# A change to a kernel

A Trainium2 kernel in raw Bass. Each change is traced through the code before it is run; then its result is given, and at the end why.

## The inputs

The reference program's inputs, by name, type and shape:

~~~text
x: float32 [6250, 128]
src: int32 [106250]
dst: int32 [106250]
edge_attr_128: float32 [106250, 128]
L0_gnn_phm_rule: float32 [4, 4, 4]
L0_gnn_W: float32 [4, 32, 32]
L0_gnn_bias: float32 [128]
L0_gnn_beta: float32 []
L1_gnn_W: float32 [128, 128]
L1_gnn_a: float32 [64]
~~~

## The kernel

This version passes the check below. Parts that the changes do not touch are left out, as marked.

~~~python
import concourse.bass as bass
from concourse import mybir
from contextlib import ExitStack
F32 = mybir.dt.float32
BF16 = mybir.dt.bfloat16
I32 = mybir.dt.int32
ALU = mybir.AluOpType
ACT = mybir.ActivationFunctionType
P = 128
def sweep(eng, count, unroll, stages, reach=2, until=None):
    def static_step(s):
        for lag, stage in stages:
# ... lines 13 to 18 left out
    with eng.Fori(first, turns) as i:
# ... lines 20 to 24 left out
def straight(count, stages):
    for s in range(count + max(lag for lag, _ in stages)):
        for lag, stage in stages:
            if 0 <= s - lag < count:
                stage(s - lag)
def apart(eng):
    eng.nop(nofuse=True)
def later(item, n):
    return not isinstance(item, int) or item >= n
def gnn_kernel(nc, x_in, src_in, dst_in, ea_in, rule_in, w0_in, bias_in, beta_in, w1_in, a_in, out):
    N, D = x_in.shape
    E = src_in.shape[0]
    PH = rule_in.shape[0]
    DB = D // PH
    HD = a_in.shape[0] // 2
    H = D // HD
    GB = 4
    GE = GB * P
    RING = 8
    NG = -(-E // (GE * RING)) * RING
    NB = NG * GB
    CT = -(-NB // P)
    FULL = E // P
    NT = -(-N // P)
    LAST = N - (NT - 1) * P
    NBAT = -(-NT // GB)
# ... lines 51 to 56 left out
    HALF = RING // 2
# ... lines 58 to 60 left out
    WGT = 4
    HRING = 4
    assert NT % GB == 1 and (NBAT - 1) % WXB == 0 and WGT == WXB and NG % RING == 0
    ctx = ExitStack()
    with ctx:
        def sb(name, shape, dt=F32):
            return ctx.enter_context(nc.sbuf_tensor(name, shape, dt))
        def sem(name):
            return ctx.enter_context(nc.semaphore(name))
        def sems(name, n):
            return [sem(f"{name}{i}") for i in range(n)]
        h_dram = nc.dram_tensor("h_dram", [N, D], F32, kind="Internal").ap()
        wx_dram = nc.dram_tensor("wx_dram", [N + WIN, TW], F32, kind="Internal").ap()
# ... lines 74 to 89 left out
        rule_rep = sb("rule_rep", [P, PH, PH])
        w0_rep = sb("w0_rep", [P, PH, DB])
        phm = sb("phm", [P, PH, DB])
        phm_term = sb("phm_term", [P, PH, DB])
# ... lines 94 to 97 left out
        flag_b = sb("flag_b", [P, CT, P], BF16)
        blk_f = sb("blk_f", [P, CT, 3])
        blk_pair = sb("blk_pair", [P, 2, CT])
        blk_i = sb("blk_i", [2 * CT, P], I32)
        blk_row = sb("blk_row", [1, 2, CT * P], I32)
        packed = sb("packed", [1, CT * P // GB], I32)
        part = sb("part", [1, CT * P // GB], I32)
        meta = sb("meta", [P, CT * P // GB, 2 * GB], I32)
        nodes = sb("nodes", [P, NT, D])
# ... lines 107 to 109 left out
        stats = sb("stats", [P, NT, 6])
        mean_2 = sb("mean_2", [P, NT])
        spread_v = sb("spread_v", [P, NT])
        newton = sb("newton", [P, NT])
        norm = sb("norm", [P, 2, NT])
# ... lines 115 to 118 left out
        FIN = 4
# ... lines 120 to 122 left out
        def over(buffer):
            flat = buffer[:, :, :] if len(buffer.shape) == 3 else buffer[:, :, :, :].rearrange("p a b c -> p a (b c)")
            return flat.rearrange("p a b -> p (a b)")[:, 0:CT * P].rearrange("p (t e) -> p t e", e=P)
        acc = sb("acc", [P, 2, N + WIN])
        h_rows = acc[:, 0, 0:NBAT * GE].rearrange("p (b t d) -> p b t d", b=NBAT, d=D)
# ... lines 128 to 132 left out
        diff = sb("diff", [P, 2, GE])
        drop = sb("drop", [P, RING])
        scale = sb("scale", [P, RING])
# ... lines 136 to 146 left out
        dst_i, prev_i, src_i = (over(b).bitcast(I32) for b in (pos, elu_e, fin))
        dst_f, src_f, start_f = (over(b) for b in (aggT, hT, seg_max))
        sums = ctx.enter_context(nc.psum_tensor("sums", [P, 2, 2, WIN], F32))
# ... lines 150 to 159 left out
        LDX = 7
# ... lines 161 to 163 left out
        src_in_sbuf = sem("src_in_sbuf")
        dst_in_sbuf = sem("dst_in_sbuf")
        prev_in_sbuf = sem("prev_in_sbuf")
        weights_in = sem("weights_in")
        x_loaded = sems("x_loaded", LDX)
# ... lines 169 to 173 left out
        src_rows = sem("src_rows")
# ... lines 175 to 180 left out
        blk_T = sem("blk_T")
        flags_made = sem("flags_made")
        blk_made = sem("blk_made")
        flags_stored = sem("flags_stored")
        blk_loaded = sem("blk_loaded")
        a_made = sem("a_made")
        aug_psum = sem("aug_psum")
        aug_ready = sem("aug_ready")
        phm_ready = sem("phm_ready")
        beta_ready = sem("beta_ready")
# ... lines 191 to 200 stand in the diff
        mid_log = sem("mid_log")
        mid_seed = sem("mid_seed")
        mid_near = sem("mid_near")
        mid_lifted = sem("mid_lifted")
        mid_quot = sem("mid_quot")
        mid_agg = sem("mid_agg")
        mid_out = sem("mid_out")
        mid_h = sem("mid_h")
        mid_hT_psum = sem("mid_hT_psum")
        mid_hT = sem("mid_hT")
# ... lines 211 to 245 left out
                multiplied=sem(f"multiplied{k}"),
                summed=sem(f"summed{k}"),
                merged=sem(f"merged{k}"),
                factored=sem(f"factored{k}"),
                acts=sem(f"acts{k}"),
            )
        L0, L1 = layer_sems(0), layer_sems(1)
        TABLE_BANKS = ((0, GB), (GB, CT))
        W_DMA = 3 + 2 * PH + H
        self_res = sem("self_res")
# ... lines 256 to 261 stand in the diff
            eng.tensor_tensor(tiles, tiles, bias_all[:, :].rearrange("p (a d) -> p a d", a=1).to_broadcast([P, t, D]),
                              ALU.add).then_inc(done, 1)
        def extent(b):
            return (1, LAST) if b == NBAT - 1 else (GB, P)
        def last(stage, back, **where):
            g = NG - 1 - back
            stage(g, g % RING, g // RING, **where)
        block = ctx.enter_context(nc.Block())
        def offsets(eng, g):
            word = eng.value_load(packed[0:1, bass.ds(g, 1)], min_val=0, max_val=(WIN - P) * (1 + OFF + OFF * OFF))
            parts = (word % OFF, word // OFF % OFF, word // (OFF * OFF))
            return [0] + [nc.s_assert_within(eng.snap(x), 0, WIN - P, skip_runtime_bounds_check_because=
                                             "9 bits each, made by a min with WIN - P") for x in parts]
        @block.sync
        def _(sp):
            step = (NT - 1) // (LDX - 1)
            for k in range(LDX - 1):
                sp.dma_start(nodes[:, k * step:(k + 1) * step, :],
                             x_in[k * step * P:(k + 1) * step * P, :].rearrange("(t p) d -> p t d", p=P)
                             ).then_inc(x_loaded[k], 16)
            sp.wait_ge(node_pad, 1)
            sp.dma_start(nodes[0:LAST, NT - 1, :], x_in[(NT - 1) * P:N, :]).then_inc(x_loaded[LDX - 1], 16)
            ct = CT - 1
# ... lines 285 to 315 stand in the diff
                    sp.wait_ge(k["onehots"], g - (RING - HALF))
                    apart(sp)
                    if k is L0:
                        for q in range(HRING):
                            sp.wait_ge(k["gathered"][q], 64 * (2 * use - (s < HALF)))
                            apart(sp)
                    else:
                        for q in range(s, s + HALF):
                            sp.wait_ge(k["gathered"][q], 64 * use)
                        apart(sp)
                sp.dma_start(meta_g[:, half, :], meta[:, bass.ds(g, HALF), :]).then_inc(k["listed"][s // HALF], 16)
            def load_flags(g, s, k, rows):
# ... lines 328 to 331 left out
                sp.dma_start(flags[0:rows, s // HALF, :], run.to_broadcast([rows, HALF * GE + 1])
# ... lines 333 to 339 left out
            def load_rows(g, s, use):
                if later(g, RING):
                    sp.wait_ge(L0["multiplied"], g - (RING - 1))
                if isinstance(g, int) and (g + 1) * GE > E:
                    whole = (E - g * GE) // P
                    rest = E - g * GE - whole * P
# ... lines 346 to 349 left out
                    if rest > 0:
                        sp.dma_start(msg[0:rest, s, whole, 0:D], ea_in[E - rest:E, :]).then_inc(L0["loaded"][s], 16)
# ... lines 352 to 364 left out
            sp.dma_start(flag_dram[0:ct * P * P].rearrange("(t c e) -> c t e", c=P, e=P), flag_b[:, 0:ct, :]
                         ).then_inc(flags_stored, 16)
            sp.dma_start(flag_dram[ct * P * P:NB * P + P].rearrange("(c e) -> c e", e=P),
                         flag_b[0:NB - ct * P + 1, ct, :]).then_inc(flags_stored, 16)
# ... lines 369 to 380 left out
            def store_wx(b, u, use):
                sp.wait_ge(mid_wx, b + 1)
                if isinstance(b, int) and b == NBAT - 1:
                    sp.dma_start(wx_dram[b * GE:N, :], msg[0:LAST, u, 0, :]).then_inc(wx_stored[u], 16)
# ... lines 385 to 389 left out
            def load1(g, s, use):
# ... lines 391 to 397 left out
                first = sp.value_load(blk_row[0:1, 1, bass.ds(g * GB, 1)], min_val=0, max_val=N - 1)
# ... lines 399 to 405 left out
            def store_out(b):
                t, r = extent(b)
                sp.wait_ge(fin_out, b + 1)
                if t == 1:
                    sp.dma_start(out[b * GE:N, :], res[0:r, b % FIN, 0:D]).then_inc(out_stored[b % FIN], 16)
# ... lines 411 to 413 left out
            straight(NBAT, [(0, store_out)])
            for u in range(FIN):
                sp.wait_ge(out_stored[u], 16 * ((NBAT - 1 - u) // FIN + 1))
        def loads0(g):
            if (g + 1) * GE <= E:
                return 1
            left = max(E - g * GE, 0)
            return (left >= P) + (left % P > 0)
        @block.gpsimd
        def _(pool):
            pool.memset(dst_i[:, CT - 1, :], NOWHERE).then_inc(pads_in, 1)
            pool.memset(prev_i[:, :, :], NOWHERE).then_inc(pads_in, 1)
            pool.memset(src_i[:, CT - 1, :], 0).then_inc(pads_in, 1)
# ... lines 427 to 445 left out
            pool.affine_select(out=head_mask[:, :], in_=head_mask[:, :], pattern=[[HD, H]], compare_op=ALU.is_ge,
                               fill=0.0, base=HD - 1, channel_multiplier=-1).then_inc(self_pool, 1)
            pool.affine_select(out=head_spread[:, :], in_=head_spread[:, :], pattern=[[-1, D]], compare_op=ALU.is_ge,
                               fill=0.0, base=HD - 1, channel_multiplier=HD).then_inc(self_pool, 1)
            pool.iota(iota_i[:, :], pattern=[[1, P]], base=0, channel_multiplier=0).then_inc(self_pool, 1)
            pool.wait_ge(self_pool, 13)
            pool.tensor_copy(iota_f[:, :], iota_i[:, :]).then_inc(self_pool, 1)
            pool.memset(spare[:, :], 1.0).then_inc(self_pool, 1)
            pool.memset(zero_row[:, :], 0.0).then_inc(self_pool, 1)
# ... lines 455 to 467 stand in the diff
                    pool.wait_ge(first_src, 16)
                    if g == 2:
                        pool.wait_ge(key_out, len(TABLE_BANKS))
                elif s < HALF:
                    pool.wait_ge(L0["listed"][0], 16 * use)
                else:
                    pool.wait_ge(L0["listed"][1], 16 * (use + 1))
                if later(g, HRING):
                    pool.wait_ge(L0["lifted"], g - (HRING - 1))
                apart(pool)
                for b in range(GB):
                    pool.indirect_dma_start(hg[:, s % HRING, b, :], None, h_dram,
# ... lines 480 to 486 stand in the diff
                if b % 2 == 0:
                    add_bias(pool, b, bias_even)
            straight(NBAT, [(0, even_bias)])
            def near0(b):
                w = LAST if b == NBAT - 1 else GE
                seed = ring_h[:, b % HRING, 0:w]
                pool.wait_ge(mid_seed, b + 1)
                if b >= 2:
                    pool.wait_ge(mid_lifted, b - 1)
                pool.tensor_tensor(diff[:, b % 2, 0:w], acc[:, 1, b * GE:b * GE + w], seed, ALU.mult).then_inc(mid_near, 1)
                pool.wait_ge(mid_near, b + 1)
                pool.tensor_tensor(seed, acc[:, 0, b * GE:b * GE + w], seed, ALU.mult).then_inc(mid_quot, 1)
            straight(NBAT, [(0, near0)])
# ... lines 500 to 511 left out
            def residual_sum(b):
                if b % 2:
                    pool.wait_ge(fin_above, b // 2 + 1)
                    tiles = above[:, b % FIN, :].rearrange("p (t d) -> p t d", d=D)
                    pool.tensor_tensor(tiles, tiles, nodes[:, b * GB:(b + 1) * GB, :], ALU.add).then_inc(fin_sum, 1)
            straight(NBAT, [(0, residual_sum)])
        @block.scalar
        def _(act):
            ct = CT - 1
            tail = FULL - ct * P
            def rows(flat, lo, n):
                return flat[lo:lo + n * P].rearrange("(c e) -> c e", e=P)
            def load_list(flat, tile, done):
                act.dma_start(tile[:, 0:ct, :], flat[0:ct * P * P].rearrange("(t c e) -> c t e", c=P, e=P)).then_inc(done, 16)
                act.dma_start(tile[0:tail, ct, :], rows(flat, ct * P * P, tail)).then_inc(done, 16)
                act.dma_start(tile[tail:tail + 1, ct, 0:E - FULL * P],
                              flat[FULL * P:E].rearrange("(a e) -> a e", a=1)).then_inc(done, 16)
# ... lines 529 to 562 stand in the diff
                               ).then_inc(key_out, 1)
            def logs(b):
                if b < RING:
                    return onehot[:, b, :, :].rearrange("p b n -> p (b n)")
                return log_rows[:, (b - RING) * GE:(b - RING + 1) * GE]
            def merge(g, s, use, k, read_out, where=own_sums):
                if not (isinstance(g, int) and g == 0):
                    node = act.value_load(blk_row[0:1, 1, bass.ds(g * GB, 1)], min_val=0, max_val=N - 1)
                act.wait_ge(k["summed"], g + 1)
                if isinstance(g, int) and g == 0:
# ... lines 573 to 579 left out
                act.activation(carried[:, :], acc[:, :, bass.ds(node, 1)].rearrange("p k a -> p (k a)"), ACT.Copy,
                               scale=scale[:, s:s + 1]).then_inc(k["acts"], 1)
                act.wait_ge(k["acts"], g)
                apart(act)
                act.activation(acc[:, 0, bass.ds(node, 1)], where[:, 0, 0:1], ACT.Identity,
                               bias=carried[:, 0:1])
                act.activation(acc[:, 1, bass.ds(node, 1)], where[:, 1, 0:1], ACT.Identity,
                               bias=carried[:, 1:2])
                act.activation(acc[:, :, bass.ds(node + 1, WIN - 1)], where[:, :, 1:WIN], ACT.Copy
                               ).then_inc(k["merged"], 1)
            act.wait_ge(weights_in, 16 * W_DMA)
# ... lines 591 to 597 stand in the diff
                    act.wait_ge(L0["summed"], g - (WGT - 1))
                act.activation(wgt[:, s % WGT, :, :], shift_psum.rearrange("p (b d) -> p b d", b=GB), ACT.Exp)
                if later(g, 1):
                    act.wait_ge(L0["multiplied"], g)
                act.activation(wgt_psum, shift_psum, ACT.Exp).then_inc(L0["weighed"], 1)
                act.wait_ge(L0["dropped"], g + 1)
# ... lines 604 to 610 stand in the diff
                act.wait_ge(L0["gathered"][s % HRING], 64 * (turn + 1))
                if later(g, 1):
                    act.wait_ge(L0["added"], g)
                act.activation(row_psum, ring_h[:, s % HRING, :], ACT.Copy).then_inc(L0["lifted"], 1)
            sweep_edges(act, [(5, merge0), (0, lift0), (3, weigh0)], until=NG - 1)
            last(weigh0, 3)
            last(merge0, 5)
            last(weigh0, 2)
            last(lift0, 0)
            last(merge0, 4)
# ... lines 621 to 631 left out
            def seed0(b):
# ... lines 633 to 636 left out
                act.activation(ring_h[:, b % HRING, 0:w], logs(b)[:, 0:w], ACT.Exp, scale=-1.0).then_inc(mid_seed, 1)
            def lift_near0(b):
# ... lines 639 to 642 left out
                act.activation(bank[b % HRING][:, 0:w], diff[:, b % 2, 0:w], ACT.Copy).then_inc(mid_lifted, 1)
            for b in range(HRING):
                log0(b)
            for b in range(HRING):
                seed0(b)
            for b in range(HRING - 1):
                lift_near0(b)
            for b in range(HRING, NBAT):
                log0(b)
            lift_near0(HRING - 1)
            for b in range(HRING, NBAT):
                seed0(b)
# ... lines 655 to 661 stand in the diff
                for t in range(1 if b == NBAT - 1 else GB):
                    n = b * GB + t
                    ins = act.activation(hn[:, b % 2, t, :], nodes[:, n, :], ACT.Relu,
                                         bias=norm[:, 1, n:n + 1], scale=norm[:, 0, n:n + 1])
                ins.then_inc(mid_h, 1)
            straight(NBAT, [(0, h1)])
            def weigh1(g, s, use):
                act.wait_ge(L1["shifted"], g + 1)
                if later(g, 1):
                    act.wait_ge(L1["multiplied"], g)
# ... lines 672 to 677 left out
                act.activation(scale[:, s:s + 1], bank[3][:, 64 + s:65 + s], ACT.Exp).then_inc(L1["factored"], 1)
# ... lines 679 to 694 left out
            def elu(b):
                t, r = extent(b)
# ... lines 697 to 699 left out
                if b % 2:
                    if b >= FIN:
                        act.wait_ge(fin_out, b - FIN + 1)
                    act.activation(above[0:r, b % FIN, 0:t * D], y, ACT.Relu).then_inc(fin_above, 1)
                act.activation(below, y, ACT.Relu, scale=-1.0).then_inc(fin_neg, 1)
                act.wait_ge(fin_neg, b + 1)
                act.activation(below, below, ACT.Exp, scale=-1.0).then_inc(fin_exp, 1)
            straight(NBAT, [(0, elu)])
        @block.vector
        def _(dve):
            dve.memset(nodes[:, NT - 1, :], 0.0).then_inc(node_pad, 1)
            links = [0]
            def link(ins):
                links[0] += 1
                ins.then_inc(setup_dve, 1)
                dve.wait_ge(setup_dve, links[0])
            def statistics(b):
                apart(dve)
                for t in range(1 if isinstance(b, int) and b == NBAT - 1 else GB):
# ... lines 719 to 731 stand in the diff
                for step in range(3):
# ... lines 733 to 763 stand in the diff
            link(dve.tensor_tensor(start_f[:, :, :], dst_i[:, :, :], prev_i[:, :, :], ALU.not_equal))
            dve.tensor_scalar(flag_b[:, :, :], start_f[:, :, :], -BIG, None, ALU.mult).then_inc(flags_made, 1)
            dve.wait_ge(base_found, 1)
            dve.wait_ge(dst_rows, 1)
            link(dve.tensor_tensor(blk_f[:, :, 0], dst_f[:, :, 0], bank[3][:, GE - CT:GE], ALU.subtract))
            link(dve.tensor_copy(blk_f[:, :, 1], bank[3][:, GE - CT:GE]))
            link(dve.tensor_scalar(blk_pair[:, 0, :], blk_f[:, :, 0], 0.0, float(WIN - P), ALU.max, ALU.min))
            link(dve.tensor_tensor(blk_pair[:, 1, :], blk_pair[:, 0, :], blk_f[:, :, 1], ALU.add))
            dve.tensor_tensor(dst_f[:, :, :], dst_f[:, :, :],
                              blk_pair[:, 1, :].rearrange("p (t a) -> p t a", a=1).to_broadcast([P, CT, P]), ALU.subtract
# ... lines 774 to 785 stand in the diff
            link(dve.tensor_tensor(packed[:, :], packed[:, :], off_b[:, :, 2], ALU.bitwise_or))
            link(dve.tensor_scalar(part[:, :], packed[:, :], 9, None, ALU.logical_shift_left))
            dve.tensor_tensor(packed[:, :], part[:, :], off_b[:, :, 1], ALU.bitwise_or).then_inc(packed_ready, 1)
            dve.wait_ge(weights_in, 16 * W_DMA)
            for n in range(PH):
                left = rule_rep[:, n, :].rearrange("p (j a) -> p j a", a=1).to_broadcast([P, PH, DB])
                right = w0_rep[:, n:n + 1, :].to_broadcast([P, PH, DB])
                link(dve.tensor_tensor((phm if n == 0 else phm_term)[:, :, :], left, right, ALU.mult))
                if n:
                    link(dve.tensor_tensor(phm[:, :, :], phm[:, :, :], phm_term[:, :, :], ALU.add))
            dve.sem_inc(phm_ready, 1)
            dve.tensor_scalar(neg_ident[:, :], ident[:, :], -1.0, None, ALU.mult)
            dve.tensor_scalar(beta_ident[:, :], ident[:, :], beta[:, 0:1], None, ALU.mult).then_inc(beta_ready, 1)
            for j in range(2):
                ins = dve.tensor_scalar(a_heads[:, j * H:(j + 1) * H], head_mask[:, :], a_col[:, j:j + 1], None, ALU.mult)
            ins.then_inc(a_made, 1)
# ... lines 802 to 804 left out
            def one_hot(g, s, use, k):
# ... lines 806 to 809 left out
                for b in range(GB):
                    ins = dve.tensor_scalar(onehot[:, s, b, :], iota_f[:, :], key[:, b:b + 1], None, ALU.is_equal)
                ins.then_inc(k["onehots"], 1)
            def segment_max(g, s, use, k, n, data):
# ... lines 814 to 816 left out
                lo = s % HALF * GE
                flag = flags[0:n, s // HALF, lo:lo + GE + 1]
# ... lines 819 to 824 left out
                dve.tensor_tensor_scan(run, flag[:, 0:GE], data, before, ALU.add, ALU.max
# ... lines 826 to 829 left out
                dve.tensor_tensor_scan(seg_max[0:n, par, ::-1], flag[:, GE:0:-1], run[:, ::-1], -BIG,
                                       ALU.add, ALU.max).then_inc(k["scanned"], 1)
                dve.wait_ge(k["scanned"], 2 * g + 2)
                if not (isinstance(g, int) and g == 0):
                    if later(g, RING):
                        dve.wait_ge(k["factored"], g - (RING - 1))
                    dve.scalar_tensor_tensor(drop[0:n, s:s + 1], run_end, seg_max[0:n, par, 0:1],
                                             flag[:, 0:1], ALU.subtract, ALU.add).then_inc(k["dropped"], 1)
                else:
                    dve.memset(drop[0:n, s:s + 1], 0.0).then_inc(k["dropped"], 1)
            def add0(g, s, use):
# ... lines 841 to 845 left out
                dve.tensor_tensor(msg[:, s, :, 0:D], msg[:, s, :, 0:D],
                                  row_psum.rearrange("p (b d) -> p b d", b=GB), ALU.add
# ... lines 848 to 851 left out
            def products0(g, s, use):
# ... lines 853 to 855 left out
                dve.tensor_tensor(prod[:, s % 2, :, :], wgt_psum.rearrange("p (b d) -> p b d", b=GB), msg[:, s, :, 0:D],
                                  ALU.mult).then_inc(L0["multiplied"], 1)
# ... lines 858 to 869 left out
            dve.wait_ge(key_out, len(TABLE_BANKS))
            link(dve.tensor_copy(iota_psum, iota_f[:, :]))
            sweep_edges(dve, [(0, add0), (0, one_hot0), (3, products0), (1, maxima0)], until=NG - 1)
            last(products0, 3)
            last(maxima0, 1)
            last(one_hot0, 0)
            last(add0, 0)
            last(products0, 2)
            last(maxima0, 0)
            last(products0, 1)
# ... lines 880 to 886 stand in the diff
            straight(NBAT, [(0, odd_bias)])
            def quotient0(b):
                w = LAST if b == NBAT - 1 else GE
                dve.wait_ge(mid_quot, b + 1)
                dve.wait_ge(mid_lifted, b + 1)
                rows = ring_h[:, b % HRING, 0:w]
                dve.scalar_tensor_tensor(rows, bank[b % HRING][:, 0:w], 2.0, rows, ALU.subtract, ALU.mult).then_inc(mid_agg, 1)
            def finish0(b):
                last = b == NBAT - 1
                t = 1 if last else GB
                rows = LAST if last else P
                dve.wait_ge(mid_out, b + 1)
                dve.wait_ge(bias_odd if b % 2 else bias_even, b // 2 + 1)
                tiles = nodes[0:rows, b * GB:b * GB + t, :]
                dve.tensor_tensor(tiles, tiles, sums[0:rows, b % 2, 0, 0:t * D].rearrange("p (t d) -> p t d", d=D), ALU.add
                                  ).then_inc(self_res, 1)
                dve.wait_ge(self_res, b + 1)
# ... lines 904 to 910 stand in the diff
                    dve.wait_ge(mid_wx_psum, b - 1)
                w = P if isinstance(b, int) and b == NBAT - 1 else GE
                dve.tensor_copy(hT[:, u % 2, 0:w], bank[u % 2][:, 0:w]).then_inc(mid_hT, 1)
            def wx1(b, u, use):
                dve.wait_ge(mid_wx_psum, b + 1)
                if later(b, WXB):
                    dve.wait_ge(wx_stored[u], 16 * use)
                if not (isinstance(b, int) and b == NBAT - 1):
                    dve.tensor_copy(msg[:, u, IN_BANK, :], sums[:, u % 2, 1, 0:TW])
# ... lines 920 to 925 left out
            def logits1(g, s, use):
# ... lines 927 to 930 left out
                dve.tensor_tensor(logit_v[:, :].rearrange("p (b h) -> p b h", h=H),
                                  bank[1][:, 0:GB * H].rearrange("p (b h) -> p b h", h=H),
                                  msg[:, s, :, D:D + H], ALU.add).then_inc(L1["logits"], 1)
                dve.wait_ge(L1["logits"], 2 * g + 1)
                dve.scalar_tensor_tensor(logit[:, s % WGT, :], logit_v[:, :], 0.2, logit_v[:, :], ALU.mult, ALU.max
# ... lines 936 to 939 left out
            def shift1(g, s, use):
# ... lines 941 to 943 left out
                dve.tensor_tensor(logit_d[:, s % 2, :], logit[:, s % WGT, :], bank[3][:, 0:GB * H], ALU.subtract
                                  ).then_inc(L1["shifted"], 1)
            def products1(g, s, use):
# ... lines 947 to 950 left out
                dve.tensor_tensor(prod[:, s % 2, :, :].rearrange("p b (h d) -> p b h d", h=H), head,
                                  msg[:, s, :, 0:D].rearrange("p b (h d) -> p b h d", h=H), ALU.mult
# ... lines 953 to 964 left out
            def divide(b):
                t, r = extent(b)
# ... lines 967 to 975 left out
                dve.tensor_tensor(y.rearrange("p (k d) -> p k d", d=HD),
                                  bank[b % HRING][0:r, 0:t * D].rearrange("p (k d) -> p k d", d=HD),
                                  inv.rearrange("p (k a) -> p k a", a=1).to_broadcast([r, t * H, HD]),
                                  ALU.mult).then_inc(fin_y, 1)
                if b % 2 == 0:
# ... lines 981 to 983 left out
                    dve.scalar_tensor_tensor(above[0:r, b % FIN, 0:t * D].rearrange("p (t d) -> p t d", d=D),
                                             y.rearrange("p (t d) -> p t d", d=D), 0.0,
                                             nodes[0:r, b * GB:b * GB + t, :], ALU.max, ALU.add).then_inc(fin_pos, 1)
            def finish1(b):
                t, r = extent(b)
# ... lines 989 to 995 left out
                dve.scalar_tensor_tensor(res[0:r, b % FIN, 0:t * D], bank[b % HRING][0:r, 0:t * D], -1.0,
                                         above[0:r, b % FIN, 0:t * D], ALU.add, ALU.add).then_inc(fin_out, 1)
            straight(NBAT, [(0, divide), (2, finish1)])
        @block.tensor
        def _(pe):
            pe.wait_ge(const_ready, 1)
            pe.matmul(bank[3][:, :], zero_row[0:1, 0:P], zero_row[0:1, :], start=True, stop=True)
            def turn_table(rows_f, first, done):
                for half, (lo, hi) in enumerate(TABLE_BANKS):
                    for t in range(lo, hi):
                        pe.transpose(bank[first + half][:, (t - lo) * P:(t - lo + 1) * P], rows_f[:, t, :], ident[:, :]
                                     ).then_inc(done, 1)
            pe.wait_ge(src_rows, 1)
            turn_table(src_f, 0, src_T)
            pe.wait_ge(dst_rows, 1)
            pe.matmul(bank[3][:, GE - CT:GE], group_pick[:, :], dst_f[:, :, 0], start=True, stop=True).then_inc(base_found, 1)
            pe.wait_ge(key_rows, 1)
            pe.transpose(sums[0:2 * CT, 1, 0, 0:P], blk_pair[:, :, :].rearrange("p k t -> p (k t)"), ident[:, :]
# ... lines 1014 to 1022 left out
            for par in range(1):
                for j in range(2):
                    ins = pe.matmul(sums[:, par, j, :], zero_row[0:1, 0:P], zero_row[0:1, :], start=True, stop=True)
            def segment_sums(g, s, k, where=own_sums, free=0):
# ... lines 1027 to 1034 left out
                for b in range(GB):
                    off = offset[b]
                    for j, (what, slot) in enumerate(((prod, par), (wgt, s % WGT))):
                        ins = pe.matmul(where[:, j, bass.ds(off, P)], what[:, slot, b, :], onehot[:, s, b, :],
                                        start=(b == 0), stop=(b == GB - 1), skip_group_check=True)
                ins.then_inc(k["summed"], 1)
            def turn0(g, s, use):
# ... lines 1042 to 1044 left out
                for b in range(GB):
                    ins = pe.matmul(bank[s % 2][:, b * P:(b + 1) * P], msg[:, s, b, 0:D], beta_ident[:, :],
                                    start=True, stop=True)
                ins.then_inc(L0["msgT"], 1)
            def unturn0(g, s, use):
# ... lines 1050 to 1054 left out
                for b in range(GB):
                    ins = pe.matmul(shift_psum[:, b * P:(b + 1) * P], seg_max[:, s % 2, b * P:(b + 1) * P], neg_ident[:, :],
                                    start=False, stop=(b == GB - 1), skip_group_check=True)
                ins.then_inc(L0["unturned"], 1)
# ... lines 1059 to 1075 left out
            def layer_out(b):
                last = b == NBAT - 1
                t, rows = (1, LAST) if last else (GB, P)
# ... lines 1079 to 1081 left out
                for i in range(t):
                    ins = pe.matmul(sums[0:rows, b % 2, 0, i * D:(i + 1) * D],
                                    ring_h[:, b % HRING, i * P:i * P + rows], phm_neg[:, :], start=True, stop=True)
                ins.then_inc(mid_out, 1)
            straight(NBAT, [(0, layer_out)])
            def turn_h(b, u, use):
# ... lines 1088 to 1090 left out
                for t in range(1 if isinstance(b, int) and b == NBAT - 1 else GB):
                    ins = pe.transpose(bank[u][:, t * P:(t + 1) * P], hn[:, u, t, :], ident[:, :])
                ins.then_inc(mid_hT_psum, 1)
            def layer_in(b, u, use):
# ... lines 1095 to 1099 left out
                for t in range(1 if isinstance(b, int) and b == NBAT - 1 else GB):
                    where = sums[:, u, 1, 0:TW] if t == IN_BANK else bank[2 + u][:, t * TW:(t + 1) * TW]
                    ins = pe.matmul(where, hT[:, u, t * P:(t + 1) * P], w1_aug[:, :], start=True, stop=True)
                ins.then_inc(mid_wx_psum, 1)
            sweep(pe, NBAT, 2, [(1, turn_h), (2, layer_in)])
            pe.wait_ge(mid_wx, NBAT)
            def onehotT1(g, s, use):
# ... lines 1107 to 1109 left out
                for b in range(GB):
                    ins = pe.transpose(bank[0][:, b * P:(b + 1) * P], onehot[:, s, b, :], ident[:, :])
                ins.then_inc(L1["onehotsT"], 1)
            def targets1(g, s, use):
# ... lines 1114 to 1117 left out
                for b in range(GB):
                    ins = pe.matmul(bank[1][:, b * H:(b + 1) * H], onehotT[:, s % 2, b * P:(b + 1) * P], window[:, s, b, :],
                                    start=True, stop=True)
                ins.then_inc(L1["targets"], 1)
            def turn1(g, s, use):
# ... lines 1123 to 1125 left out
                for b in range(GB):
                    ins = pe.transpose(bank[2][0:H, b * P:(b + 1) * P], logit[:, s % WGT, b * H:(b + 1) * H], ident[:, :])
                ins.then_inc(L1["msgT"], 1)
            def unturn1(g, s, use):
# ... lines 1130 to 1135 left out
                for b in range(GB):
                    ins = pe.transpose(bank[3][:, b * H:(b + 1) * H], seg_max[0:H, s % 2, b * P:(b + 1) * P], ident[0:H, 0:H])
                ins.then_inc(L1["unturned"], 1)
# ... lines 1139 to 1152 left out
            def turn_out(b):
                t, r = extent(b)
                if b >= HRING:
                    pe.wait_ge(fin_out, b - HRING + 1)
                for i in range(t):
                    at = b * GE + i * P
                    pe.transpose(sums[0:r, b % 2, b // 2 % 2, i * D:(i + 1) * D], acc[:, 1, at:at + r], ident[:, :])
                    ins = pe.transpose(bank[b % HRING][0:r, i * D:(i + 1) * D], acc[:, 0, at:at + r], ident[:, :])
                ins.then_inc(fin_psum, 1)
            pe.wait_ge(L1["merged"], NG)
            straight(NBAT, [(0, turn_out)])
# ... lines 1164 to 1182 left out
~~~

## The check

Each version is built for the chip and then run in the instruction-level simulator with its race detector on. The run must end, and the outputs must be finite and agree with the reference within bounds. A version can fail by a data race, a semaphore race, a deadlock, NaN or inf, wrong values, a read of memory that it has not written, or a refusal by the build. The simulator fills memory that was never written with NaN and refuses most reads of bytes that still belong to an earlier tile. The race detector takes semaphore waits and drains, with what follows from them, as order. Queue order serves between TensorE's matmuls and transposes, except in the row-tile case below; on another engine it does not order a compute instruction's write after an earlier compute instruction's read, whatever the distance. It also counts as data races, when nothing orders them, two engines on one PSUM bank and 32-partition quadrant, reads included; two matmuls from different row tiles of one tiling mode into one bank and quadrant; and two Pool instructions in which different Q7 cores both read or both write the same 16 partitions, the cores being counted from each operand's start partition. A wait on an engine's compute instruction covers its earlier compute instructions. Most reads of SBUF or PSUM bytes last written under another tensor's name are refused, padding included.

## Change 1, to the kernel above

~~~diff
--- before.py
+++ after.py
@@ -191,10 +191,10 @@
         measured = sem("measured")
         normed = sem("normed")
         h_line = sem("h_line")
-        h_even = sem("h_even")
-        h_odd = sem("h_odd")
-        even_sum = sem("even_sum")
-        odd_sum = sem("odd_sum")
+        h_act = sem("h_act")
+        h_dve = sem("h_dve")
+        pool_sum = sem("pool_sum")
+        dve_sum = sem("dve_sum")
         h_stored = sem("h_stored")
         bias_even, bias_odd = sem("bias_even"), sem("bias_odd")
         phm_turned = sem("phm_turned")
@@ -256,6 +256,16 @@
         packed_ready = sem("packed_ready")
         def sweep_edges(eng, stages, until=None):
             sweep(eng, NG, RING, stages, reach=RING, until=until)
+        FRONT = 6
+        BY_DVE = (7, 9, 11)
+        BY_ACT = tuple(b for b in range(NBAT) if b not in BY_DVE)
+        POOL_SUMS = (0, 2, 4)
+        DVE_SUMS = tuple(b for b in range(NBAT) if b not in POOL_SUMS)
+        def wait_row_batch(eng, b):
+            if b in BY_DVE:
+                eng.wait_ge(h_dve, BY_DVE.index(b) + 1)
+            else:
+                eng.wait_ge(h_act, BY_ACT.index(b) + 1)
         def add_bias(eng, b, done):
             t = 1 if b == NBAT - 1 else GB
             tiles = nodes[:, b * GB:b * GB + t, :]
@@ -285,31 +295,32 @@
             sp.dma_start(w1[:, :], w1_in).then_inc(weights_in, 16)
             sp.dma_start(bias_all[:, :], bias_in.rearrange("(a d) -> a d", a=1).to_broadcast([P, D])).then_inc(weights_in, 16)
             sp.dma_start(beta[:, :], beta_in.rearrange("(a d) -> a d", a=1).to_broadcast([P, 1])).then_inc(weights_in, 16)
+            def store_h(b):
+                t, r = extent(b)
+                wait_row_batch(sp, b)
+                if t == 1:
+                    sp.dma_start(h_dram[b * GE:N, :], h_rows[0:r, b, 0, :]).then_inc(h_stored, 16)
+                else:
+                    sp.dma_start(h_dram[b * GE:(b + 1) * GE, :].rearrange("(t p) d -> p t d", p=P), h_rows[:, b, :, :]
+                                 ).then_inc(h_stored, 16)
             for i in range(PH):
                 part = slice(i * DB, (i + 1) * DB)
+                store_h(i)
                 sp.dma_start(rule_rep[part, :, :],
                              rule_in[:, i:i + 1, :].rearrange("n i j -> i n j").to_broadcast([DB, PH, PH])
                              ).then_inc(weights_in, 16)
                 sp.dma_start(w0_rep[part, :, :], w0_in.rearrange("n a b -> a n b")).then_inc(weights_in, 16)
             for h in range(H):
+                if h < FRONT - PH:
+                    store_h(PH + h)
                 with nc.allow_non_contiguous_dma(reason="a vector of 32 numbers onto partitions"):
                     sp.dma_start(a_col[h * HD:(h + 1) * HD, :], a_in.rearrange("(k d) -> d k", k=2)
                                  ).then_inc(weights_in, 16)
             sp.wait_ge(const_ready, 1)
             sp.dma_start(wx_dram[N:N + WIN, :].rearrange("(t p) d -> p t d", p=P), msg[:, 0, :, :]
                          ).then_inc(pads_stored, 16)
-            def store_h(b):
-                t, r = extent(b)
-                if b % 2:
-                    sp.wait_ge(h_odd, b // 2 + 1)
-                else:
-                    sp.wait_ge(h_even, b // 2 + 1)
-                if t == 1:
-                    sp.dma_start(h_dram[b * GE:N, :], h_rows[0:r, b, 0, :]).then_inc(h_stored, 16)
-                else:
-                    sp.dma_start(h_dram[b * GE:(b + 1) * GE, :].rearrange("(t p) d -> p t d", p=P), h_rows[:, b, :, :]
-                                 ).then_inc(h_stored, 16)
-            straight(NBAT, [(0, store_h)])
+            for b in (7, 6, 9, 8, 11, 10, 12):
+                store_h(b)
             def load_lists(g, s, use, k):
                 half = slice(s, s + HALF)
                 if later(g, RING):
@@ -455,13 +466,26 @@
             pool.memset(msg[:, :, :, :], 0.0).then_inc(self_pool, 1)
             pool.wait_ge(self_pool, 17)
             pool.memset(junk[:, :], 0.0).then_inc(const_ready, 1)
-            def even_residual(b):
-                if b % 2 == 0:
-                    t, r = extent(b)
-                    pool.wait_ge(h_even, b // 2 + 1)
-                    tiles = nodes[:, b * GB:b * GB + t, :]
-                    pool.tensor_tensor(tiles, tiles, h_rows[:, b, 0:t, :], ALU.add).then_inc(even_sum, 1)
-            straight(NBAT, [(0, even_residual)])
+            ct = CT - 1
+            tail = FULL - ct * P
+            def rows(flat, lo, n):
+                return flat[lo:lo + n * P].rearrange("(c e) -> c e", e=P)
+            pool.wait_ge(x_loaded[5], 16)
+            pool.dma_start(dst_i[:, 0:ct, :], dst_in[0:ct * P * P].rearrange("(t c e) -> c t e", c=P, e=P)).then_inc(dst_in_sbuf, 16)
+            pool.dma_start(dst_i[0:tail, ct, :], rows(dst_in, ct * P * P, tail)).then_inc(dst_in_sbuf, 16)
+            pool.dma_start(dst_i[tail:tail + 1, ct, 0:E - FULL * P],
+                           dst_in[FULL * P:E].rearrange("(a e) -> a e", a=1)).then_inc(dst_in_sbuf, 16)
+            pool.dma_start(prev_i[0:1, 0, 1:P], dst_in[0:P - 1].rearrange("(a e) -> a e", a=1)).then_inc(prev_in_sbuf, 16)
+            pool.dma_start(prev_i[1:P, 0, :], rows(dst_in, P - 1, P - 1)).then_inc(prev_in_sbuf, 16)
+            pool.dma_start(prev_i[:, 1:ct, :], dst_in[P * P - 1:ct * P * P - 1].rearrange("(t c e) -> c t e", c=P, e=P)
+                           ).then_inc(prev_in_sbuf, 16)
+            pool.dma_start(prev_i[0:tail, ct, :], rows(dst_in, ct * P * P - 1, tail)).then_inc(prev_in_sbuf, 16)
+            pool.dma_start(prev_i[tail:tail + 1, ct, 0:E - FULL * P + 1],
+                           dst_in[FULL * P - 1:E].rearrange("(a e) -> a e", a=1)).then_inc(prev_in_sbuf, 16)
+            pool.wait_ge(h_dve, len(BY_DVE))
+            for b in POOL_SUMS:
+                tiles = nodes[:, b * GB:(b + 1) * GB, :]
+                pool.tensor_tensor(tiles, tiles, h_rows[:, b, :, :], ALU.add).then_inc(pool_sum, 1)
             pool.wait_ge(h_stored, 16 * NBAT)
             def gather0(g, s, use):
                 if isinstance(g, int) and g < HALF:
@@ -480,7 +504,8 @@
                                             bass.IndirectOffsetOnAxis(ap=meta_g[:, s, b:b + 1], axis=0)
                                             ).then_inc(L0["gathered"][s % HRING], 16)
             sweep_edges(pool, [(0, gather0)])
-            pool.wait_ge(even_sum, (NBAT + 1) // 2)
+            pool.wait_ge(pool_sum, len(POOL_SUMS))
+            pool.wait_ge(dve_sum, len(DVE_SUMS))
             pool.wait_ge(weights_in, 16 * W_DMA)
             pool.wait_ge(L0["dropped"], NG)
             def even_bias(b):
@@ -529,34 +554,28 @@
             act.wait_ge(pads_in, 3)
             act.wait_ge(x_loaded[2], 16)
             load_list(src_in, src_i, src_in_sbuf)
-            act.wait_ge(x_loaded[4], 16)
-            load_list(dst_in, dst_i, dst_in_sbuf)
-            act.dma_start(prev_i[0:1, 0, 1:P], dst_in[0:P - 1].rearrange("(a e) -> a e", a=1)).then_inc(prev_in_sbuf, 16)
-            act.dma_start(prev_i[1:P, 0, :], rows(dst_in, P - 1, P - 1)).then_inc(prev_in_sbuf, 16)
-            act.dma_start(prev_i[:, 1:ct, :], dst_in[P * P - 1:ct * P * P - 1].rearrange("(t c e) -> c t e", c=P, e=P)
-                          ).then_inc(prev_in_sbuf, 16)
-            act.dma_start(prev_i[0:tail, ct, :], rows(dst_in, ct * P * P - 1, tail)).then_inc(prev_in_sbuf, 16)
-            act.dma_start(prev_i[tail:tail + 1, ct, 0:E - FULL * P + 1],
-                          dst_in[FULL * P - 1:E].rearrange("(a e) -> a e", a=1)).then_inc(prev_in_sbuf, 16)
             act.wait_ge(const_ready, 1)
             act.activation(spare[:, :], spare[:, :], ACT.Exp, scale=0.0)
-            act.wait_ge(normed, 1)
-            def even_h(b):
-                if b % 2 == 0:
-                    t, r = extent(b)
-                    for i in range(t):
-                        n = b * GB + i
-                        ins = act.activation(h_rows[:, b, i, :], nodes[:, n, :], ACT.Relu,
-                                             bias=norm[:, 1, n:n + 1], scale=norm[:, 0, n:n + 1])
-                    ins.then_inc(h_even, 1)
-            straight(NBAT, [(0, even_h)])
+            def h_by_act(b):
+                t, r = extent(b)
+                for i in range(t):
+                    n = b * GB + i
+                    ins = act.activation(h_rows[:, b, i, :], nodes[:, n, :], ACT.Relu,
+                                         bias=norm[:, 1, n:n + 1], scale=norm[:, 0, n:n + 1])
+                ins.then_inc(h_act, 1)
             meta_t = meta[:, :, :].rearrange("p (t g) k -> p t g k", t=CT)
             def table(half, at):
                 lo, hi = TABLE_BANKS[half]
                 return bank[at][:, 0:(hi - lo) * P].rearrange("p (t g b) -> p t g b", t=hi - lo, b=GB)
+            act.wait_ge(normed, 1)
+            for b in range(FRONT):
+                h_by_act(b)
             for half, (lo, hi) in enumerate(TABLE_BANKS):
                 act.wait_ge(src_T, hi)
                 act.activation(meta_t[:, lo:hi, :, 0:GB], table(half, half), ACT.Copy).then_inc(src_out, 1)
+            act.wait_ge(normed, 2)
+            for b in BY_ACT[FRONT:]:
+                h_by_act(b)
             for half, (lo, hi) in enumerate(TABLE_BANKS):
                 act.wait_ge(key_T, hi)
                 act.activation(meta_t[:, lo:hi, :, GB:2 * GB].bitcast(F32), table(half, 2 + half), ACT.Copy
@@ -591,7 +610,7 @@
             act.wait_ge(blk_loaded, 16)
             act.wait_ge(key_out, len(TABLE_BANKS))
             act.wait_ge(h_stored, 16 * NBAT)
-            act.wait_ge(even_sum, (NBAT + 1) // 2)
+            act.wait_ge(pool_sum, len(POOL_SUMS))
             def weigh0(g, s, use):
                 act.wait_ge(L0["unturned"], g + 1)
                 if later(g, WGT):
@@ -604,7 +623,7 @@
                 act.activation(scale[:, s:s + 1], drop[:, s:s + 1], ACT.Exp).then_inc(L0["factored"], 1)
             def merge0(g, s, use, where=own_sums):
                 if isinstance(g, int) and g == 0:
-                    act.wait_ge(odd_sum, NBAT // 2)
+                    act.wait_ge(dve_sum, len(DVE_SUMS))
                 merge(g, s, use, L0, None, where)
             def lift0(g, s, use):
                 turn = 2 * use + (s >= HRING)
@@ -655,7 +674,7 @@
                 if b > HRING:
                     lift_near0(b - 1)
             lift_near0(NBAT - 1)
-            act.wait_ge(normed, 2)
+            act.wait_ge(normed, 3)
             def h1(b):
                 if b >= 2:
                     act.wait_ge(mid_hT_psum, b - 1)
@@ -719,13 +738,14 @@
                     ins = dve.bn_stats(stats[:, bass.ds(b * GB + t, 1), :].rearrange("p a k -> p (a k)"),
                                        nodes[:, bass.ds(b * GB + t, 1), :].rearrange("p a d -> p (a d)"))
                 ins.then_inc(measured, 1)
-            def norm_all_nodes():
-                y, t, v = norm[:, 0, :], newton[:, :], spread_v[:, :]
-                link(dve.tensor_tensor(t, stats[:, :, 1], stats[:, :, 4], ALU.subtract))
+            def norm_nodes(lo, hi):
+                y, t, v, m = norm[:, 0, lo:hi], newton[:, lo:hi], spread_v[:, lo:hi], mean_2[:, lo:hi]
+                one, two = stats[:, lo:hi, 0:3], stats[:, lo:hi, 3:6]
+                link(dve.tensor_tensor(t, one[:, :, 1], two[:, :, 1], ALU.subtract))
                 link(dve.scalar_tensor_tensor(y, t, 0.25, t, ALU.mult, ALU.mult))
-                link(dve.tensor_tensor(v, stats[:, :, 2], stats[:, :, 5], ALU.add))
+                link(dve.tensor_tensor(v, one[:, :, 2], two[:, :, 2], ALU.add))
                 link(dve.scalar_tensor_tensor(v, v, 1.0 / D, y, ALU.mult, ALU.add))
-                link(dve.tensor_tensor(mean_2[:, :], stats[:, :, 1], stats[:, :, 4], ALU.add))
+                link(dve.tensor_tensor(m, one[:, :, 1], two[:, :, 1], ALU.add))
                 link(dve.tensor_scalar(v, v, EPS, None, ALU.add))
                 link(dve.tensor_scalar(t.bitcast(I32), v.bitcast(I32), 1, None, ALU.logical_shift_right))
                 link(dve.tensor_scalar(y.bitcast(I32), t.bitcast(I32), -1, 0x5F3759DF, ALU.mult, ALU.add))
@@ -733,31 +753,36 @@
                     link(dve.scalar_tensor_tensor(t, y, -0.5, y, ALU.mult, ALU.mult))
                     link(dve.tensor_tensor(t, t, v, ALU.mult))
                     link(dve.scalar_tensor_tensor(y, t, 1.5, y, ALU.add, ALU.mult))
-                dve.scalar_tensor_tensor(norm[:, 1, :], mean_2[:, :], -0.5, y, ALU.mult, ALU.mult).then_inc(normed, 1)
+                dve.scalar_tensor_tensor(norm[:, 1, lo:hi], m, -0.5, y, ALU.mult, ALU.mult).then_inc(normed, 1)
             per = (NT - 1) // (LDX - 1) // GB
-            for k in range(LDX - 1):
+            front_parts = FRONT // per
+            for k in range(front_parts):
+                dve.wait_ge(x_loaded[k], 16)
+                for b in range(k * per, (k + 1) * per):
+                    statistics(b)
+            dve.wait_ge(measured, FRONT)
+            norm_nodes(0, FRONT * GB)
+            dve.wait_ge(src_in_sbuf, 48)
+            dve.tensor_copy(src_f[:, :, :], src_i[:, :, :]).then_inc(src_rows, 1)
+            for k in range(front_parts, LDX - 1):
                 dve.wait_ge(x_loaded[k], 16)
                 for b in range(k * per, (k + 1) * per):
                     statistics(b)
             dve.wait_ge(x_loaded[LDX - 1], 16)
             statistics(NBAT - 1)
             dve.wait_ge(measured, NBAT)
-            norm_all_nodes()
-            dve.wait_ge(src_in_sbuf, 48)
-            dve.tensor_copy(src_f[:, :, :], src_i[:, :, :]).then_inc(src_rows, 1)
-            dve.wait_ge(normed, 1)
-            def odd_h(b):
-                if b % 2:
-                    line = diff[:, b // 2 % 2, :]
-                    for i in range(GB):
-                        n = b * GB + i
-                        ins = dve.tensor_scalar(line[:, i * D:(i + 1) * D], nodes[:, n, :],
-                                                norm[:, 0, n:n + 1], norm[:, 1, n:n + 1], ALU.mult, ALU.add)
-                    ins.then_inc(h_line, 1)
-                    dve.wait_ge(h_line, b // 2 + 1)
-                    dve.tensor_scalar(h_rows[:, b, :, :].rearrange("p t d -> p (t d)"), line, 0.0, None, ALU.max
-                                      ).then_inc(h_odd, 1)
-            straight(NBAT, [(0, odd_h)])
+            norm_nodes(FRONT * GB, NT)
+            dve.wait_ge(normed, 2)
+            for k, b in enumerate(BY_DVE):
+                line = diff[:, k % 2, :]
+                for i in range(GB):
+                    n = b * GB + i
+                    ins = dve.tensor_scalar(line[:, i * D:(i + 1) * D], nodes[:, n, :],
+                                            norm[:, 0, n:n + 1], norm[:, 1, n:n + 1], ALU.mult, ALU.add)
+                ins.then_inc(h_line, 1)
+                dve.wait_ge(h_line, k + 1)
+                dve.tensor_scalar(h_rows[:, b, :, :].rearrange("p t d -> p (t d)"), line, 0.0, None, ALU.max
+                                  ).then_inc(h_dve, 1)
             dve.wait_ge(dst_in_sbuf, 48)
             dve.tensor_copy(dst_f[:, :, :], dst_i[:, :, :]).then_inc(dst_rows, 1)
             dve.wait_ge(prev_in_sbuf, 80)
@@ -774,12 +799,11 @@
                               ).then_inc(key_rows, 1)
             dve.wait_ge(blk_T, 1)
             dve.tensor_copy(blk_i[:, :], sums[0:2 * CT, 1, 0, 0:P]).then_inc(blk_made, 1)
-            def odd_residual(b):
-                if b % 2:
-                    tiles = nodes[:, b * GB:(b + 1) * GB, :]
-                    dve.tensor_tensor(tiles, tiles, h_rows[:, b, :, :], ALU.add).then_inc(odd_sum, 1)
-            dve.wait_ge(h_odd, NBAT // 2)
-            straight(NBAT, [(0, odd_residual)])
+            for b in DVE_SUMS:
+                t, r = extent(b)
+                wait_row_batch(dve, b)
+                tiles = nodes[:, b * GB:b * GB + t, :]
+                dve.tensor_tensor(tiles, tiles, h_rows[:, b, 0:t, :], ALU.add).then_inc(dve_sum, 1)
             dve.wait_ge(blk_loaded, 16)
             off_b = blk_row[0:1, 0, :].rearrange("a (g b) -> a g b", b=GB)
             link(dve.tensor_scalar(packed[:, :], off_b[:, :, 3], 9, None, ALU.logical_shift_left))
@@ -880,7 +904,8 @@
             last(products0, 0)
             dve.tensor_scalar(phm_neg[:, :], phm[:, :, :].rearrange("p j b -> p (j b)"), -1.0, None, ALU.mult
                               ).then_inc(phm_turned, 1)
-            dve.wait_ge(odd_sum, NBAT // 2)
+            dve.wait_ge(dve_sum, len(DVE_SUMS))
+            dve.wait_ge(pool_sum, len(POOL_SUMS))
             def odd_bias(b):
                 if b % 2:
                     add_bias(dve, b, bias_odd)
@@ -904,7 +929,7 @@
                 statistics(b)
             straight(NBAT, [(0, quotient0), (2, finish0)])
             dve.wait_ge(measured, 2 * NBAT)
-            norm_all_nodes()
+            norm_nodes(0, NT)
             def hT1(b, u, use):
                 dve.wait_ge(mid_hT_psum, b + 1)
                 if later(b, 2):
~~~

### Trace

1. The hunks, in order.
 - Semaphores h_even, h_odd, even_sum, odd_sum become h_act, h_dve, pool_sum, dve_sum.
 - FRONT = 6, BY_DVE, BY_ACT, POOL_SUMS, DVE_SUMS and `wait_row_batch` are added.
 - SP: `store_h` moves up among the weight loads; the rest follow in the order 7, 6, 9, 8, 11, 10, 12.
 - Pool: the dst and prev loads arrive, `even_residual` goes, and a loop over POOL_SUMS comes in behind `wait_ge(h_dve, ...)`.
 - Pool, before the biases: waits on pool_sum and dve_sum.
 - ACT: the dst and prev loads leave; `h_by_act` runs in two parts around the src table copies.
 - ACT: waits on pool_sum, dve_sum and normed 3 are renamed or renumbered.
 - DVE: `norm_nodes(lo, hi)` runs twice in the front; `BY_DVE` rows use diff; DVE_SUMS follow.
 - DVE: both sums are waited for before `odd_bias`, and layer 1 uses `norm_nodes(0, NT)`.

2. Sizes. The order list ends at batch 12 as the last one, so NBAT = 13 and NT = 49. LDX = 7 gives step 8 and per = 2, so front_parts = 3 and batches 0..5 are measured from x_loaded[0..2]. BY_ACT = 0..6, 8, 10, 12 (ten). DVE_SUMS = 1, 3, 5, 6, 7, 8, 9, 10, 11, 12 (ten). POOL_SUMS = 0, 2, 4. Every batch is summed once.

3. SP order. With 32-wide heads and D = 128, H = 4; PH = 4 fits FRONT - PH = 2. Batches 0..3 are stored in the PH loop, 4 and 5 in the H loop, then seven more: thirteen, matching `16 * NBAT`. Does SP now block something that ACT needs for h? The x loads, the last included, are issued before these waits. ACT needs pads_in, x_loaded[2], const_ready and normed 1, which come from Pool, SP's early loads and DVE. The weights are waited for only later by DVE and ACT. No cycle appears here.

4. Split norm. The first call writes norm, newton, spread_v and mean_2 at 0:24 after `dve.wait_ge(measured, FRONT)`; the second writes 24:49. ACT reads norm 0:24 after `act.wait_ge(normed, 1)`, disjoint from the second call's bytes. The remaining ACT batches start after normed 2 and layer 1 after normed 3. The third call overwrites all of norm; DVE by then has passed `wait_row_batch(dve, 12)`, which is h_act 10, so ACT's old reads are over. Closed.

5. DVE rows. k = 0, 1, 2 use diff slots 0, 1, 0. At k = 2 the write to slot 0 follows k = 0's `ALU.max` read. Queue order alone would not serve, but `dve.wait_ge(h_line, 2)` at k = 1 waits on an instruction later than that read and so covers it. Each row's own read-after-write has `dve.wait_ge(h_line, k + 1)`, which meets the Trainium skill's VectorE page: the pipeline drain does not make a same-engine read-after-write safe. Closed.

6. Loads moved to Pool. Does the DMA into dst_i overtake the memset of tile CT-1? Pool first passes `pool.wait_ge(self_pool, 17)`, on instructions later than the three pads_in memsets, so they are covered. Three DMAs give dst_in_sbuf 48 and five give prev_in_sbuf 80, as DVE awaits. No dtype or engine restriction is met by these plain copies.

7. DVE sums. For b = 1, `wait_row_batch(dve, 1)` waits h_act >= 2; for b = 6, h_act >= 7; for b = 7, h_dve >= 1; for b = 12, h_act >= 10. These order both h_rows (written) and nodes (read by the same batch's activations) before the in-place add. The earlier `bn_stats` reads are covered by `measured >= NBAT`. Closed.

8. Pool sums. The lines are `pool.wait_ge(h_dve, len(BY_DVE))`, then for b = 0, 2, 4 `pool.tensor_tensor(tiles, tiles, h_rows[:, b, :, :], ALU.add)`. The rows h_rows[:, 0], [:, 2], [:, 4] are written by ACT in `h_by_act`, announced by `h_act` 1, 3 and 5. Pool waits only on h_dve. Does h_dve = 3 imply h_act >= 5 by some chain?
 DVE's waits before its last `then_inc(h_dve, 1)` are x_loaded[0..6], measured, setup_dve, normed 1 and 2 (only 2 is awaited), src_in_sbuf 48 and h_line.
 - x_loaded comes from SP loads issued before any `store_h`.
 - measured, setup_dve, normed and h_line are DVE's own.
 - src_in_sbuf comes from `load_list(src_in, ...)`, which ACT issues before `act.wait_ge(normed, 1)` and thus before any h activation.
 None carries anything back from an h activation. `statistics` and `norm_nodes` print whole across code and diff, and neither awaits h_act.

9. Pool's other waits between const_ready and the sum: `pool.wait_ge(x_loaded[5], 16)` is an SP load from before the stores. Pool's earlier setup precedes const_ready, which ACT itself awaits before its first h activation; a setup wait on h_act would make a cycle, so none can hide there in a running kernel. The `h_stored` wait, which would imply every h_act, stands after the sums.

10. What the missing order means. ACT writes h_rows batch 0 (acc, partitions 0..127) and Pool reads those bytes; ACT also reads nodes batch 0 as activation input while Pool rewrites nodes in place. Both pairs are ACT against Pool with no semaphore path. In time ACT probably finishes six batches well before DVE has measured the rest and done its three rows, so the values may even come right. The architecture page of the Trainium skill says engines run in parallel and only semaphores synchronise them, so that slack is not an order; the detector takes waits as order.

11. Remaining places. `merge0` at g = 0 waits dve_sum 10, and ACT waited pool_sum 3 and h_stored before, so acc is free of h_rows readers. `even_bias` and `odd_bias` wait for both sums, needed since batches 6, 8, 10, 12 are now summed by DVE and biased by Pool, and b = 1, 3, 5 stay with DVE. ACT's src table copy waits src_T, whose source src_rows is raised after the first norm without needing ACT's h rows: no cycle. Key and block transposes do not wait on ACT's later h batches. None of these fails.

12. Weighing. No deadlock, build refusal or count error was found. The one fault is step 8: Pool's reads of h_rows and writes of nodes for batches 0, 2, 4 are ordered after h_dve only, while their producer and other reader is ACT, behind h_act. It holds on every schedule for a detector that follows semaphores, whatever the timing. The forecast is a data race between the ACT activations and Pool's residual add.

Verdict before the run: it fails with a data race (chance of passing: 5 in 100).

### Result

The version failed with a data race.

~~~text
RaceCondition: Single-core race (core 0)
READ(acc) without proper synchronization with prior op WRITE(acc) which is Activation instruction #5, but this READ is only synchronized with Activation instructions through #0.
Prior Instruction I-3531 : ACT Activation wait:S[normed]>=1 out=[dt.float32@acc_set:[[13524, 128], [1, 128]]] in=[dt.float32@nodes_set:[[6272, 128], [1, 128]], dt.float32@norm_set+49:[[98, 128], [1, 1]], dt.float32@norm_set:[[98, 128], [1, 1]], 0] func=ActivationFunctionType.Relu 
Current Instruction I-2662 :  PL TensorTensor wait:S[h_dve]>=3 out=[dt.float32@nodes_set:[[6272, 128], [1, 512]]] in=[dt.float32@nodes_set:[[6272, 128], [1, 512]], dt.float32@acc_set:[[13524, 128], [1, 512]]] op=AluOpType.add  update:S[pool_sum]++1
~~~

## Trying a fix

Step 8 found it. I-3531 is ACT's tile 0 activation writing acc, which holds h_rows; I-2662 is Pool's 512-wide batch 0 sum behind S[h_dve]>=3. "Through #0" means no Activation is covered. Pool needs h_act 1, 3 and 5; `wait_row_batch` supplies them inside the loop.

~~~diff
--- before.py
+++ after.py
@@ -485,4 +485,5 @@
             pool.wait_ge(h_dve, len(BY_DVE))
             for b in POOL_SUMS:
+                wait_row_batch(pool, b)
                 tiles = nodes[:, b * GB:(b + 1) * GB, :]
                 pool.tensor_tensor(tiles, tiles, h_rows[:, b, :, :], ALU.add).then_inc(pool_sum, 1)
~~~

`wait_row_batch(pool, b)` waits for h_act 1, 3 and 5 for batches 0, 2 and 4, which orders both ACT's writes of h_rows and its reads of nodes before Pool's sums. The five ACT batches up to h_act 5 need const_ready and normed 1, both raised before Pool's wait, so no cycle arises. The h_dve wait still covers DVE's bn_stats reads. The remaining risk is a second race hidden behind this one, in the moved loads or in left-out lines. Chance of passing: 88 in 100.

The patched version passed the check.

The run confirms that waits on h_act 1, 3 and 5 close the race and that no second fault was hidden; the patched version was not run on a chip. The patch cures the fault and gives up only Pool's freedom to start a sum before ACT's batch is done. SP's stores and DVE's sums already call `wait_row_batch`, so no other place needs mending. The moved loads and the split norm were run only together, so the run does not test either alone.

## Why change 1 failed

The architecture page of the Trainium skill says that engines run in parallel and synchronise only through semaphores. Before the change `even_residual` waited on h_even, which ACT raised for each batch that Pool summed. In the failing version Pool's wait on h_dve orders it after DVE only, so nothing on a chip forces ACT to finish first; it was not run on one.

The trace in hindsight. Step 8 decided it, and it holds: h_dve = 3 implies no h_act value. Recounted: 49 node tiles, 13 batches, ten in BY_ACT, ten in DVE_SUMS, and 48 and 80 for the lists. The second hazard of step 10, Pool's write of nodes against ACT's read, is not in the message; the patched version's wait covers it too. Steps 3 and 11 found no cycle, partly from unprinted lines; the patched version, which adds only the wait, bears that out. Step 11 gives too wide a reason for one wait: it explains why `even_bias` must come after DVE's sums, but `odd_bias` touches only odd batches, all of them summed by DVE, so that reason does not make its wait on pool_sum needed.

To carry over. When rows are re-divided among engines and one semaphore is split by producer, check each consumer batch by batch: its waits or drains must lead, directly or through a chain of other waits and drains, to the compute instruction that writes that batch or a later one of its engine, and before an in-place write also to the instructions that read the old data. Another engine's semaphore serves only if such a chain runs through it; usually finishing later is not enough.
